# A change to a kernel

A Trainium2 kernel in Tile. Each change is traced through the code before it is run; then its result is given, and at the end why.

## The inputs

From the reference program:

~~~python
kernel_name = 'mk_adj_preln_d4_adj_64_1405c8'
~~~

The reference program's inputs, by name, type and shape:

~~~text
x: float32 [8, 2048, 64]
adj: float32 [2048, 2048]
L0_gnn_embedding: float32 [2048, 16]
L0_gnn_weight: float32 [16, 3, 64, 64]
L0_gnn_bias: float32 [16, 64]
L1_gnn_intervention_value: float32 [1, 64]
L1_gnn_W1: float32 [64, 128]
L1_gnn_b1: float32 [64]
L1_gnn_W2: float32 [64, 64]
L1_gnn_b2: float32 [64]
L2_gnn_w_nl: float32 [64, 2]
L2_gnn_b_nl: float32 [64]
L2_gnn_w_out: float32 [64, 64]
L2_gnn_b_out: float32 [64]
L3_gnn_a: float32 [128, 1]
~~~

## The kernel

This version passes the check below. Parts that the changes do not touch are left out, as marked.

~~~python
from contextlib import ExitStack, nullcontext
import concourse.bass as bass
import concourse.tile as tile
from concourse import mybir
from concourse.masks import make_identity
from concourse._compat import with_exitstack
F32 = mybir.dt.float32
F32R = mybir.dt.float32r
BF16 = mybir.dt.bfloat16
I32 = mybir.dt.int32
U8 = mybir.dt.uint8
U16 = mybir.dt.uint16
# ... lines 13 to 18 left out
INV_SQRT2 = 2.0 ** -0.5
KR, QE, CAP = 80.0, 50.0, 26.0
def kernel_body(tc: tile.TileContext, *args):
    nc = tc.nc
    with tc.tile_pool(name="flagp", bufs=1) as flagp:
        flag = flagp.tile([1, 1], I32, name="flag")
        last = uniform_path(tc, flag, *args)
# ... lines 26 to 50 left out
):
    nc = tc.nc
    P = 128
    B, N, C = x.shape
    NP = B // 2
    NCH = N // P
    NB = N // 512
    D, K = weight.shape[0], weight.shape[1]
    DG = 512 // C
    G2 = 2 * NCH
    dram = ctx.enter_context(tc.tile_pool(name="dram", bufs=1, space=bass.MemoryType.DRAM))
    pro, prx = ExitStack(), ExitStack()
    psums = [pro.enter_context(tc.tile_pool(name="psump", bufs=1, space=bass.MemoryType.PSUM))]
    consts = ctx.enter_context(tc.tile_pool(name="consts", bufs=1))
# ... lines 65 to 75 stand in the diff
        dram.tile([NB, 2, P, 512], U16, name=f"hp{layer}_{p}") for p in range(NP)
    ] for layer in range(2)]
    def bank(tag, name):
        return psums[-1].tile([P, 512], F32, tag=tag, name=name)
    def keep_warm(tag, times):
        warm = bank(tag, "warm")
        for _ in range(times):
            nc.tensor.matmul(warm[:, :P], ones, ones, start=True, stop=True)
    def block(tag, name, bufs):
        return work.tile([P, 4, 2 * C], F32, tag=tag, name=name, bufs=bufs)
# ... lines 86 to 95 left out
    def part(nb):
        return slice(4 * nb, 4 * nb + 4)
    def rows_of(a, m):
        return a.rearrange("(b p t) n -> b t p n", p=P, t=4)[m // 4, m % 4]
# ... lines 100 to 103 left out
    def nodes(acc):
        return acc.rearrange("p j f -> p (j f)").rearrange("p (e j c) -> p j e c", e=2, c=C)
    def load_x(layer, p, nb, queue=nc.sync):
        acc = block("acc", f"acc_{layer}_{p}_{nb}", 2)
        fill_x(acc, layer, p, nb, queue)
        return acc
    def fill_x(acc, layer, p, nb, queue=nc.sync):
        if layer == 0:
# ... lines 112 to 118 stand in the diff
        return t.bitcast(U16)
    def store_planes(h, layer, p, nb):
        pl = bits(block("sq", f"pl_{layer}_{p}_{nb}", 1).rearrange("p t f -> p (t f)"))
        hv = bits(h.rearrange("p t f -> p (t f)")).rearrange("p (q s) -> p s q", s=2)
        pl = pl.rearrange("p (s q) -> p s q", s=2)
        for s in range(2):
            nc.scalar.copy(pl[:, s], hv[:, s])
        nc.gpsimd.dma_start(hp[layer][p][nb].rearrange("s p q -> p s q"), pl)
    splits = []
    def split_next():
# ... lines 129 to 135 stand in the diff
                pt[:, s],
                hp[layer][p][nb, s].rearrange("p (t f) -> (p t) f", t=4),
                transpose=True,
            )
        return pt
    def join_planes(pt, out):
        ov = bits(out).rearrange("f (t n s) -> f s t n", t=4, s=2)
        for s in range(2):
            nc.scalar.copy(ov[:, s], pt[:, s].rearrange("f (n t) -> f t n", t=4))
        return out
    def load_crow(nb, name, tag="crow"):
        t = work.tile([P, 512], F32, tag=tag, name=f"crow_{name}", bufs=2)
        nc.sync.dma_start(t, crowD[:, nb * 512:(nb + 1) * 512].to_broadcast([P, 512]))
        return t
# ... lines 150 to 157 left out
    squares, lows, stored, products = [], [], [], []
    ahead = []
# ... lines 160 to 163 left out
        nc.vector.tensor_reduce(each(mean), nodes(xt), axis=AX.X, op=ALU.add)
# ... lines 165 to 178 left out
        powers.append(nc.gpsimd.tensor_tensor(rstd, var, mhalf, op=ALU.pow))
# ... lines 180 to 186 left out
    def norm_relu(xt, name, done, out_=None):
        n = norm_stages(xt, name, done, out_)
        next(n)
        pending.append([n, 2])
    def go_on():
        with tc.issue_after(ahead.pop().ins) if ahead else nullcontext():
            for e in list(pending):
                next(e[0])
                e[1] -= 1
                if e[1] == 0:
                    pending.remove(e)
        if lastp:
            split_next()
        ahead.clear()
        if later:
            later.pop(0)()
    def all_done():
        while pending:
# ... lines 205 to 212 stand in the diff
        copies.append(nc.scalar.copy(Hv, src))
        def rest():
            lows.append(nc.vector.tensor_tensor(Lv, src, Hv.bitcast(F32), op=ALU.subtract))
        rest() if later is None else later.append(rest)
        return Hq, Lq
    def scaled(ps, out, crow):
        crow, to = (a.rearrange("p (t q) -> p t q", t=4) for a in (crow, out))
# ... lines 220 to 224 left out
    def product(hl, nb, name, out, crow, fill={}, tag="mm"):
        ps = bank(tag, f"bv_{name}")
        chunks(ps, hl, nb, range(NCH), fill)
        return scaled(ps, out, crow)
    def chunks(ps, hl, nb, ms, fill={}):
# ... lines 230 to 236 stand in the diff
                fill[m]()
    def transposed(src, name):
        pt = psums[-1].tile([P, 4, P], F32, tag="tr", name=f"pt_{name}")
        for t in range(4):
            nc.tensor.transpose(pt[:, t, :], src(t), ident)
        return pt
    def to_feat(h, out, name):
        pt = transposed(lambda t: h[:, t, :], name)
        nc.scalar.copy(out, pt.rearrange("p t n -> p (t n)"))
# ... lines 246 to 255 stand in the diff
                also(z)
            stored.append(
# ... lines 258 to 269 stand in the diff
    x01, loads = [], []
    def load_x01(queue):
        p, nb = norm_order[len(x01)]
        nm = f"x_{p}_{nb}"
        if p == 1:
            t = term(1, nm).rearrange("p (j f) -> p j f", j=4)
        else:
            t = block("acc" if nb < 2 else "crow", nm, 2)
# ... lines 278 to 285 stand in the diff
            tensor=adj.tensor, offset=adj.offset + 4 * q * (P * N + P),
            ap=[[N, P], [P * N + P, 4], [1, P]],
        )))
    def make_cols(q):
        for t in range(4):
            nc.vector.scalar_tensor_tensor(
                dg[q][:, t, :], dg[q][:, t, :], 1.0, ident,
# ... lines 293 to 304 stand in the diff
            with tc.issue_after(order[-1].ins):
                f(i)
            order.append(loads[-1])
    def behind_a(f, made):
        with tc.issue_after(chain_a[-1].ins) if chain_a else nullcontext():
            f()
        chain_a.append(made[-1])
# ... lines 312 to 318 stand in the diff
    def make_crow(nb):
        pg = transposed(lambda t: cols[:, 4 * nb + t, :].to_broadcast([P, P]), f"c_{nb}")
        tag = "crow" if nb < 2 else "acc"
        crow = work.tile([P, 512], F32, tag=tag, name=f"crow_{nb}", bufs=2)
        nc.vector.tensor_copy(
            crow.rearrange("p (t q) -> p t q", t=4),
# ... lines 325 to 330 left out
    dg = [spare("HL"[q % 2], f"dg_{q}").rearrange("p (j n) -> p j n", j=4) for q in range(NB)]
# ... lines 332 to 359 left out
    def bias_products(last):
        for g in range(2):
# ... lines 362 to 365 left out
            nc.gpsimd.dma_start(
                biasD[:, 8 * g:8 * g + 8, :], bnb[g].rearrange("p (j c) -> p j c", c=C)
            )
# ... lines 369 to 391 stand in the diff
    def behind_v(f):
        with tc.issue_after(chain_v[-1].ins) if chain_v else nullcontext():
            f()
    def low():
        behind_v(rests.pop(0))
# ... lines 397 to 399 left out
        p, nb = norm_order[k]
# ... lines 401 to 419 left out
        stage(k, 2)
    def step(p, m, banks):
# ... lines 422 to 428 stand in the diff
    banks = [[bank(f"b{4 * p + nb}", f"bv_{p}_{nb}a") for nb in range(4 - p)] for p in range(2)]
    keep_warm("tr", 34)
    for _ in range(2):
# ... lines 432 to 436 left out
    with tc.issue_after(order[-1].ins):
        order.append(make_mask())
    for i in range(2):
# ... lines 440 to 450 stand in the diff
    low()
    stage(1, 2)
    plan = {
        1: ((row, 5), (xb, 4), (row, 6)), 2: ((xb, 5), (row, 7), (load_emb, 0)),
# ... lines 455 to 461 stand in the diff
    for m in range(NCH):
        if m == 12:
# ... lines 464 to 484 left out
        last = step(0, m, banks[0])
        if m > 0:
            with tc.issue_after(last.ins):
                last = step(1, m - 1, banks[1])
        if m > 13:
            with tc.issue_after(last.ins):
                for nb in (0, 1) if m == 14 else (2, 3):
# ... lines 492 to 513 stand in the diff
    for m in range(NCH):
        if m in (2, 7, 12):
# ... lines 516 to 533 stand in the diff
            t.rearrange("p (b c) -> p b c", b=2),
            bass.AP(tensor=src.tensor, offset=src.offset, ap=[[0, P], [0, 2], [1, C]]),
        )
# ... lines 537 to 548 stand in the diff
        col(b1[:, None], 1, "b1c", b1c)
        b2c = col(b2[:, None], 1, "b2c")
        bnl = col(b_nl[:, None], 1, "bnl")
        wn = col(w_nl, 2, "wnl")
        ws = consts.tile([P, 1], F32, name="wsum")
        raw = block("z", "wz0", 3)
# ... lines 555 to 563 left out
        ps = psums[-1].tile([P, 4, P], F32, tag="tr", name="wP")
        b2b, bnb = b2c.to_broadcast([P, P]), bnl.to_broadcast([P, P])
        pairs = ((raw[:, 2], tr[:, 0]), (raw[:, 2], tr[:, 1]), (b2b, tr[:, 1]), (bnb, tr[:, 3]))
        for i, (lhsT, rhs) in enumerate(pairs):
            nc.tensor.matmul(ps[:, i, :], lhsT, rhs, start=True, stop=True)
        nc.vector.tensor_copy(pr, ps)
        p1 = bank("tr", "wb1s")
        nc.tensor.matmul(p1[:, :1], tr[:, 0], b2c, start=True, stop=True)
# ... lines 572 to 580 stand in the diff
        nc.gpsimd.dma_start(wD[:, 4:8], pr)
        yield
    w1e = consts.tile([P, P], F32, name="w1e")
    ivt = consts.tile([P, 1], F32, name="ivt")
# ... lines 585 to 587 left out
        return lastp[0].tile([P, 512], F32, tag="fm", name=name, bufs=4)
    two = (slice(0, C), slice(C, P))
    mapped = []
    def back_two(fTs, wmat, name):
        ps = psums[-1].tile([P, 2, 512], F32, tag="big", name=f"bn_{name}")
# ... lines 593 to 604 left out
        ps = bank("mm", f"bn_{name}").rearrange("p (t f) -> p t f", t=4)
# ... lines 606 to 611 left out
    def begin_next(n, q):
        if n >= len(items):
            return
        layer, p = items[n]
        nm = f"{layer}_{p}_{q}"
        hl, gT = ops.setdefault(n, ([], []))
# ... lines 618 to 624 stand in the diff
            nc.scalar.copy(gT[0][:, 0:1], ivt)
    def first_operand(q):
        hl, gT = ops[0]
        hl.append(halves(back_whole(gT[q], w1e, f"u_{q}"), f"u_{q}"))
# ... lines 629 to 634 left out
    def rows4(r, times=4):
        return r.rearrange("p (b c) -> p b c", b=2)[:, None].to_broadcast([P, times, 2, C])
    def store_h(z, p, nb):
        nc.gpsimd.dma_start(hs[p][:, part(nb), :], z)
    def keep(p, nb, acc, name, more, store=store_h):
# ... lines 640 to 784 stand in the diff
        if len(tested) == NCH * NB:
            return
        i, q = divmod(len(tested), NB)
        rows, part_ = slice(i * P, (i + 1) * P), slice(q * 512, (q + 1) * 512)
        st = lastp[0].tile([P, 512], F32, name="st", bufs=3)
        nc.sync.dma_start(st, adj[rows, part_])
        mt = lastp[0].tile([P, 512], BF16, name="mt", bufs=3)
        nc.sync.dma_start(mt, MD[part_, rows], transpose=True)
# ... lines 793 to 795 left out
        st, mt = tested[k]
# ... lines 797 to 813 left out
    def step1(n, p, st, hl, gT):
        last = st == 2
        nm = f"1_{p}_{st}"
# ... lines 817 to 861 left out
        other = n > 0 and st == 0
        fill = {}
# ... lines 864 to 874 left out
        chunks(ps0, hl, 0, halves_of[1])
        scale(ps0, 0)
        add(0)
        go_on()
        chunks(ps1, hl, 1, halves_of[1])
# ... lines 880 to 885 stand in the diff
            fill = {5: lambda: begin_next(n + 1, 0), 11: lambda: begin_next(n + 1, 1)}
        chunks(ps2, hl, 2, range(NCH), fill)
# ... lines 888 to 892 left out
        fill = {}
        if last and n + 1 < NP:
            fill = {6: lambda: begin_next(n + 1, 2), 9: lambda: halve_two(n + 1, 0)}
        elif last:
            fill = {
                4: lambda: (begin_next(n + 1, 0), begin_next(n + 1, 1)),
                12: lambda: begin_next(n + 1, 2),
            }
        ps3 = sums_of(3)
        chunks(ps3, hl, 3, range(NCH), fill)
# ... lines 903 to 908 stand in the diff
        carry.append(put_off)
        return hl_new, g_new
    def layer1(n, p):
        hl, gT = ops[n]
        for st in range(3):
            hl, gT = step1(n, p, st, hl, gT)
# ... lines 915 to 921 left out
    def finish2(g, count=1):
# ... lines 923 to 938 left out
        p, nb = divmod(g, NB)
# ... lines 940 to 971 left out
        for nb in range(NB):
# ... lines 973 to 983 left out
        hl, _ = ops[n]
# ... lines 985 to 995 left out
        for nb in range(NB):
# ... lines 997 to 1014 left out
            e = lastp[0].tile([P, 512], F32, tag="st", name=f"e_{nm}", bufs=3)
# ... lines 1016 to 1023 left out
    for _ in range(3):
        test_load()
    for n, (layer, p) in enumerate(items):
# ... lines 1027 to 1050 left out
):
    nc = tc.nc
    P = 128
    B, N, C = x.shape
    NP = B // 2
    NCH = N // P
    NB = N // 512
    D, K = weight.shape[0], weight.shape[1]
    DG = 512 // C
    G2 = 2 * NCH
    consts = ctx.enter_context(tc.tile_pool(name="g_consts", bufs=1))
    adjp = ctx.enter_context(tc.tile_pool(name="g_adjp", bufs=1))
    work = ctx.enter_context(tc.tile_pool(name="g_work", bufs=2))
    small = ctx.enter_context(tc.tile_pool(name="g_small", bufs=2))
    dram = ctx.enter_context(tc.tile_pool(name="g_dram", bufs=1, space=bass.MemoryType.DRAM))
    psum = ctx.enter_context(tc.tile_pool(name="g_psum", bufs=2, space=bass.MemoryType.PSUM))
    adjT = adjp.tile([P, NB, NCH, 512], F32, name="adjT")
    xs = [dram.tile([P, NCH, 2 * C], F32, name=f"g_xs{p}") for p in range(NP)]
    def node_tile(name):
        return work.tile([P, NCH, 2 * C], F32, tag="nm", name=name)
    def feat_tile(name):
        return work.tile([P, N], F32, tag="fm", name=name)
    def blk(tag, name, parts=P):
        return work.tile([parts, 512], F32, tag=tag, name=name)
    def bank(tag, name):
        return psum.tile([P, 512], F32, tag=tag, name=name)
# ... lines 1077 to 1082 left out
    def load_x(layer, p):
        xt = work.tile([P, NCH, 2 * C], F32, tag="x", name=f"x_{layer}_{p}")
        if layer == 0:
            for bb in range(2):
                nc.sync.dma_start(
                    xt[:, :, bb * C:(bb + 1) * C], x[2 * p + bb].rearrange("(j p) c -> p j c", p=P)
                )
        else:
            nc.sync.dma_start(xt, xs[p])
        return xt
# ... lines 1093 to 1104 left out
    def norm_relu(xt, name, pad=0):
        if pad:
            h = work.tile([P, NCH, 2, C + pad], F32, tag="nm", name=f"h_{name}")
            hg = h.rearrange("p j b c -> p (j b) c")[:, :, :C]
        else:
            h = node_tile(f"h_{name}")
            hg = groups(h)
        mean = small.tile([P, G2], F32, name="mean")
        nc.vector.tensor_reduce(mean, groups(xt), axis=AX.X, op=ALU.add)
        nc.vector.tensor_scalar(mean, mean, 1.0 / C, None, op0=ALU.mult)
        nc.vector.tensor_tensor(hg, groups(xt), spread(mean, C), op=ALU.subtract)
        var = small.tile([P, G2], F32, name="var")
        for q in range(4):
            sq = blk("blkb", f"sq_{name}_{q}")
            nc.scalar.activation(sq.rearrange("p (g c) -> p g c", c=C), hg[:, 8 * q:8 * q + 8, :], AF.Square)
            nc.vector.tensor_reduce(
                var[:, 8 * q:8 * q + 8], sq.rearrange("p (g c) -> p g c", c=C), axis=AX.X, op=ALU.add
            )
        nc.vector.tensor_scalar(var, var, 1.0 / C, EPS, op0=ALU.mult, op1=ALU.add)
        rstd = small.tile([P, G2], F32, name="rstd")
        nc.gpsimd.tensor_tensor(rstd, var, mhalf, op=ALU.pow)
        nc.vector.scalar_tensor_tensor(
            hg, hg, 0.0, spread(rstd, C), op0=ALU.max, op1=ALU.mult
        )
        return h
    def adj_mm(v, nb, name):
        ps = bank("mm", f"av_{name}_{nb}")
# ... lines 1132 to 1134 left out
    def to_feat(v, name):
        vT = feat_tile(f"T_{name}")
        for nb in range(NB):
            ps = bank("tr", f"tf_{name}_{nb}")
            for t in range(4):
                nc.tensor.transpose(ps[:, t * P:(t + 1) * P], v[:, 4 * nb + t, :], ident)
            nc.scalar.copy(vT[:, nb * 512:(nb + 1) * 512], ps)
        return vT
    x_next = load_x(0, 0)
    l0 = ExitStack()
    l0p = l0.enter_context(tc.tile_pool(name="g_l0p", bufs=1))
    emb = l0p.tile([P, NCH, D], F32, name="emb")
# ... lines 1147 to 1165 left out
    wt = l0p.tile([P, K, D * C], F32, name="wt")
    for k in range(K):
        for hf in range(2):
# ... lines 1169 to 1189 left out
    def two_halves(src, width, name, pool=None):
        t = (pool or consts).tile([P, width], F32, name=name)
        for hf in range(2):
            nc.sync.dma_start(t[hf * C:(hf + 1) * C, :], src)
        return t
    def row(src, reps, name, pool=None):
        t = (pool or consts).tile([P, reps, C], F32, name=name)
        nc.sync.dma_start(t, bass.AP(tensor=src.tensor, offset=src.offset, ap=[[0, P], [0, reps], [1, C]]))
        return t
    def block_diag_T(src, name, pool=None):
        st = blk("blka", f"st_{name}", C)
        for hf in range(2):
            nc.sync.dma_start(st[:, hf * C:(hf + 1) * C], src)
        ps = bank("tr", f"ps_{name}")
# ... lines 1204 to 1206 left out
        for hf in range(2):
# ... lines 1208 to 1218 left out
        for hf in range(2):
# ... lines 1220 to 1226 left out
        ps = bank("tr", "ps_r1e")
# ... lines 1228 to 1233 left out
        ps = bank("tr", "ps_b1s")
# ... lines 1235 to 1239 left out
        for hf in range(2):
# ... lines 1241 to 1248 left out
        wn = two_halves(w_nl, 2, "wnl", pool)
        ws = pool.tile([P, 1], F32, name="wsum")
        nc.vector.tensor_scalar(wn, wn, INV_SQRT2, None, op0=ALU.mult)
# ... lines 1252 to 1254 left out
        nm = f"0_{p}"
        t1T = feat_tile(f"t1T_{p}")
        t1 = node_tile(f"t1_{p}")
        for nb in range(NB):
# ... lines 1259 to 1270 left out
        t0T = to_feat(h, nm)
# ... lines 1272 to 1277 left out
        for nb in range(NB):
# ... lines 1279 to 1288 left out
                    y = psum.tile([P, 2, 512], F32, tag="big", name=f"y_{p}_{j}_{dg}")
# ... lines 1290 to 1304 left out
        ps = psum.tile([P, 4, 2 * C], F32, tag="big", name=f"bn_{name}")
# ... lines 1306 to 1314 left out
        steps = 3
# ... lines 1316 to 1318 left out
        for nb in range(NB):
# ... lines 1320 to 1354 left out
        for nb in range(NB):
# ... lines 1356 to 1364 left out
        for nb in range(NB):
# ... lines 1366 to 1396 left out
        E = l3p.tile([P, NCH, 2], F32, name="E")
# ... lines 1398 to 1401 left out
        nc.scalar.activation(E, s2, AF.Exp, bias=qe_col)
# ... lines 1403 to 1408 left out
        nc.vector.tensor_tensor(hg, hg, spread(Ef, C), op=ALU.mult)
# ... lines 1410 to 1413 left out
        for bb in range(2):
# ... lines 1415 to 1425 left out
                acc = psum.tile([P, 2, 512], F32, tag="big", name=f"acc_{p}_{bb}_{n2}")
# ... lines 1427 to 1450 left out
            po = psum.tile([P, 4, P], F32, tag="mm", name=f"po_{nm}")
# ... lines 1452 to 1478 left out
    nxt = {}
    nxt["x"] = x_next
    nxt["h"] = norm_relu(x_next, "0_0")
    for n in range(4 * NP):
        layer, p = n // NP, n % NP
# ... lines 1484 to 1486 left out
        if layer == 3 and p == 0:
            l3p = l3.enter_context(tc.tile_pool(name="g_l3p", bufs=2))
# ... lines 1489 to 1518 left out
def kernel(**inputs):
# ... lines 1520 to 1526 left out
    for name in _INS:
        a = _np.ascontiguousarray(inputs[name])
        arrays[f"in_{name}_dram"] = a
        args.append(nc.dram_tensor(f"in_{name}_dram", a.shape, _mybir.dt.from_np(a.dtype), kind="ExternalInput").ap())
    for i, (shape, dtype) in enumerate(_OUTS):
        dt = _mybir.dt.from_np(_np.dtype(dtype))
        args.append(nc.dram_tensor(f"out_{i}_dram", shape, dt, kind="ExternalOutput").ap())
# ... lines 1534 to 1538 left out
~~~

## The check

Each version is built for the chip and then run in the instruction-level simulator with its race detector on. The run must end, and the outputs must be finite and agree with the reference within bounds. A version can fail by a data race, a semaphore race, a deadlock, NaN or inf, wrong values, a read of memory that it has not written, or a refusal by the build. The simulator fills memory that was never written with NaN and refuses most reads of bytes that still belong to an earlier tile. Tile gives a tile its slot at its first write; tiles of one tag take their slots in the order in which the code first writes them, while other ready work may be reordered; a deadlock over slots is found when the kernel is built. The race detector takes semaphore waits and drains, with what follows from them, as order. Queue order serves between TensorE's matmuls and transposes, except in the row-tile case below; on another engine it does not order a compute instruction's write after an earlier compute instruction's read, whatever the distance. It also counts as data races, when nothing orders them, two engines on one PSUM bank and 32-partition quadrant, reads included; two matmuls from different row tiles of one tiling mode into one bank and quadrant; and two Pool instructions in which different Q7 cores both read or both write the same 16 partitions, the cores being counted from each operand's start partition. A wait on an engine's compute instruction covers its earlier compute instructions. Most reads of SBUF or PSUM bytes last written under another tensor's name are refused, padding included.

## Change 1, to the kernel above

~~~diff
--- before.py
+++ after.py
@@ -65,11 +65,22 @@
     adjp = ctx.enter_context(tc.tile_pool(name="adjp", bufs=1))
     small = ctx.enter_context(tc.tile_pool(name="small", bufs=2))
     work = ctx.enter_context(tc.tile_pool(name="work", bufs=2))
-    BT = adjp.tile([P, NCH, N], F32R, name="BT")
+    rights, mids = [ExitStack()], []
+    sums_ = rights[0].enter_context(tc.tile_pool(name="adjh", bufs=1, side="right"))
+    BTs = [
+        (sums_ if g else adjp).tile([P, 4, N], F32R, name=f"BT_{g}") for g in range(NCH // 4)
+    ]
+    def bt(m):
+        return BTs[m // 4][:, m % 4]
+    def btf(m):
+        return BTs[m // 4].bitcast(F32)[:, m % 4]
     xs = [dram.tile([P, NCH, 2 * C], F32, name=f"xs{p}") for p in range(NP)]
     hs = [dram.tile([P, NCH, 2 * C], F32, name=f"hs{p}") for p in range(NP)]
     crowD = dram.tile([1, N], F32, name="crowD")
     biasD = dram.tile([P, NCH, C], F32, name="biasD")
+    TD = [dram.tile([K, C, 4, 2, B, C], F32, name=f"TD{nb}") for nb in range(NB)]
+    yD = [dram.tile([4, 2 * B, C, C], F32, name=f"yD{nb}") for nb in range(NB)]
+    embD = dram.tile([P, N], F32, name="embD")
     t1D = dram.tile([P, N], F32, name="t1D")
     MD = dram.tile([N, N], BF16, name="MD")
     hp = [[
@@ -112,7 +123,7 @@
             return queue.dma_start(runs(acc), runs_of(x, p, nb))
         return queue.dma_start(acc, xs[p][:, part(nb), :])
     def load_h(p, nb, name, pool):
-        t = pool.tile([P, 4, 2 * C], F32, tag="hb", name=f"hb_{name}", bufs=2 if lastp else 3)
+        t = pool.tile([P, 4, 2 * C], F32, tag="hb", name=f"hb_{name}", bufs=hbufs[-1])
         (nc.sync if lastp else nc.scalar).dma_start(t, hs[p][:, part(nb), :])
         return t
     def bits(t):
@@ -129,7 +140,7 @@
         if splits:
             splits.pop(0)()
     def load_planes(layer, p, nb, pool):
-        t = pool.tile([P, 512], F32, tag="hb", name=f"pt_{layer}_{p}_{nb}", bufs=2 if lastp else 3)
+        t = pool.tile([P, 512], F32, tag="hb", name=f"pt_{layer}_{p}_{nb}", bufs=hbufs[-1])
         pt = bits(t).rearrange("f (s n) -> f s n", s=2)
         for s in range(2):
             nc.sync.dma_start(
@@ -205,8 +216,9 @@
             go_on()
     copies = []
     lastp = []
+    hbufs = [3]
     def halves(src, name, pool=None, later=None):
-        pool, bufs = (work, 6) if pool is None else (pool, 4)
+        pool, bufs = (mids[-1], 6) if pool is None else (pool, 4)
         Hq = pool.tile([P, 4, 2 * C], F32R, tag="H", name=f"H_{name}", bufs=bufs)
         Lq = pool.tile([P, 4, 2 * C], F32R, tag="L", name=f"L_{name}", bufs=bufs)
         Hv, Lv = (split(a) if len(src.shape) == 4 else a for a in (Hq, Lq))
@@ -230,7 +242,7 @@
         for m in ms:
             for i in range(2):
                 nc.tensor.matmul(
-                    ps, hl[m // 4][i][:, m % 4, :], BT[:, m, nb * 512:(nb + 1) * 512],
+                    ps, hl[m // 4][i][:, m % 4, :], bt(m)[:, nb * 512:(nb + 1) * 512],
                     start=(m == 0 and i == 0), stop=(m == NCH - 1 and i == 1),
                 )
             if m in fill:
@@ -246,10 +258,16 @@
         return out
     l0 = ExitStack()
     l0t = ctx.enter_context(tc.tile_pool(name="l0t", bufs=1))
-    l0f = []
     def term(k, name):
-        pool = l0t if k == 1 else l0f[0]
-        return pool.tile([P, 512], F32, tag=f"t{k}", name=name, bufs=(2, 4, 1)[k])
+        if k == 1:
+            return l0t.tile([P, 512], F32, tag="t1", name=name, bufs=4)
+        return l0q.tile([P, 512], F32, tag="tf", name=name, bufs=3)
+    def store_t(k, p, nb, t):
+        for e in range(2):
+            nc.sync.dma_start(
+                TD[nb][k, :, :, :, 2 * p + e, :].rearrange("i t h q -> i (t h) q"),
+                t[e * C:(e + 1) * C, :].rearrange("i (f q) -> i f q", q=C),
+            )
     def norm_0(p, nb, also=None, xt=None):
         def done(z):
             if also is not None:
@@ -258,12 +276,24 @@
                 (nc.gpsimd if xt is None else nc.scalar).dma_start(hs[p][:, part(nb), :], z)
             )
             if xt is None:
-                splits.append(lambda: store_planes(z, 0, p, nb))
+                splits.append(lambda: planed(z, p, nb))
         if xt is not None:
             return norm_stages(xt, f"0_{p}_{nb}", done, None)
-        norm_relu(load_x(0, p, nb), f"0_{p}_{nb}", done)
+        acc = load_x(0, p, nb)
+        norm_relu(acc, f"0_{p}_{nb}", done)
+        add_bias(acc, p, nb)
+    def add_bias(acc, p, nb):
+        bn = l0q.tile([P, 4, C], F32, name="bn", bufs=2)
+        nc.sync.dma_start(bn, biasD[:, part(nb), :])
+        nc.gpsimd.tensor_tensor(
+            nodes(acc), nodes(acc), bn[:, :, None, :].to_broadcast([P, 4, 2, C]), op=ALU.add
+        )
+        kept.append(nc.gpsimd.dma_start(xs[p][:, part(nb), :], acc))
     l0p = l0.enter_context(tc.tile_pool(name="l0p", bufs=1))
-    wt = l0p.tile([P, K, D * C], F32, name="wt")
+    wg = l0p.tile([P, D, K * C], F32, name="wg")
+    hlp = ExitStack()
+    mids.append(hlp.enter_context(tc.tile_pool(name="hlp", bufs=1)))
+    chain, kept = [], []
     prox = prx.enter_context(tc.tile_pool(name="prox", bufs=1))
     emb = consts.tile([P, NCH, D], F32, name="emb")
     norm_order = tuple((p, nb) for nb in range(NB) for p in range(2))
@@ -278,8 +308,7 @@
         loads.append(fill_x(t, 0, p, nb, queue))
         x01.append(t)
     def spare(tag, name):
-        return work.tile([P, 512], F32, tag=tag, name=name, bufs=6)
-    BTf = BT.bitcast(F32)
+        return mids[-1].tile([P, 512], F32, tag=tag, name=name, bufs=6)
     cols = consts.tile([P, NCH, 1], F32, name="cols")
     def load_dg(q):
         loads.append(nc.gpsimd.dma_start(dg[q], bass.AP(
@@ -293,12 +322,7 @@
                 op0=ALU.mult, op1=ALU.mult, accum_out=cols[:, 4 * q + t, :],
             )
     def load_adj(m):
-        loads.append(nc.gpsimd.dma_start(BT[:, m, :], rows_of(adj, m)))
-    def load_wt(k):
-        loads.append(nc.gpsimd.dma_start(
-            wt[:C, k, :].rearrange("i (d o) -> i d o", d=D),
-            weight[:, k].rearrange("d i o -> i d o"),
-        ))
+        loads.append(nc.gpsimd.dma_start(bt(m), rows_of(adj, m)))
     def pool_loads(behind, what):
         order.append(behind)
         for f, i in what:
@@ -312,7 +336,7 @@
     def sign(m):
         def half(hf):
             part_ = slice(hf * (N // 2), (hf + 1) * (N // 2))
-            signs.append(nc.scalar.activation(BT[:, m, part_], BTf[:, m, part_], AF.Sign))
+            signs.append(nc.scalar.activation(bt(m)[:, part_], btf(m)[:, part_], AF.Sign))
         for hf in range(2):
             behind_a(lambda: half(hf), signs)
     crows = []
@@ -369,23 +393,6 @@
     def back(src, p, nb):
         pt = transposed(lambda t: src[:, t * P:(t + 1) * P], f"t1_{p}_{nb}")
         return halves(pt, f"t1_{p}_{nb}")
-    def term1(p, hl, behind):
-        t1T, hl1 = [], []
-        def go_back(nb):
-            hl1.append(back(t1T[nb], p, nb))
-        for nb in range(NB):
-            nm = f"0_{p}_{nb}a"
-            t1T.append(product(
-                hl, nb, nm, term(1, f"t1T_{nm}"), load_crow(nb, nm),
-                fill={8: lambda: go_back(2)} if nb == 3 else {},
-            ))
-            if nb in (1, 2):
-                go_back(nb - 1)
-            go_on()
-            split_next()
-            behind(nb)
-        go_back(3)
-        return t1T, hl1
     hls = ([], [])
     rests = []
     chain_v, chain_a, signs = [], [], []
@@ -422,7 +429,7 @@
         for i in range(2):
             for nb, ps in enumerate(banks):
                 last = nc.tensor.matmul(
-                    ps, hls[p][m // 4][i][:, m % 4, :], BT[:, m, nb * 512:(nb + 1) * 512],
+                    ps, hls[p][m // 4][i][:, m % 4, :], bt(m)[:, nb * 512:(nb + 1) * 512],
                     start=(m == 0 and i == 0), stop=(m == NCH - 1 and i == 1),
                 )
         return last
@@ -440,11 +447,11 @@
         stage(0, i)
         stage(1, i)
     behind_a(lambda: signs.append(nc.scalar.activation(
-        BT[:, 0, :N // 2], BTf[:, 0, :N // 2], AF.Sign
+        bt(0)[:, :N // 2], btf(0)[:, :N // 2], AF.Sign
     )), signs)
     stage(0, 2)
     behind_v(lambda: signs.append(nc.vector.tensor_scalar(
-        BT[:, 0, N // 2:], BTf[:, 0, N // 2:], 0.0, None, op0=ALU.is_gt
+        bt(0)[:, N // 2:], btf(0)[:, N // 2:], 0.0, None, op0=ALU.is_gt
     )))
     chain_v.append(signs[-1])
     sign(1)
@@ -455,7 +462,7 @@
         3: ((row, 8), (row, 9)), 4: ((xb, 6), (row, 10), (row, 11), (load_bias, 0)),
         5: ((xb, 7), (row, 12), (row, 13)),
         6: ((row, 14), (dia, 0), (dia, 1), (row, 15), (dia, 2), (dia, 3)),
-        7: tuple((load_wt, i) for i in range(K)),
+        7: (),
     }
     with tc.issue_after(order[-1].ins):
         pool_loads(powers[1], plan[1])
@@ -492,22 +499,20 @@
                     make_crow(nb)
     with tc.issue_after(last.ins):
         step(1, NCH - 1, banks[1])
-    for k in range(K):
-        wt_load = nc.sync.dma_start(wt[C:, k, :], wt[:C, k, :])
     t1T, hl1 = [], []
     for nb in range(NB):
         t1T.append(scaled(banks[0][nb], term(1, f"t1T_0_0_{nb}"), crows[nb]))
+        store_t(1, 0, nb, t1T[nb])
     def to_t1D(ps, nb):
         tx = work.tile([P, 512], F32, tag="z", name=f"t1T_0_1_{nb}a", bufs=3)
         scaled(ps, tx, crows[nb])
         nc.gpsimd.dma_start(t1D[:, nb * 512:(nb + 1) * 512], tx)
+        store_t(1, 1, nb, tx)
     def go_back(nb):
         hl1.append(back(t1T[nb], 0, nb))
     go_back(0)
     for nb in range(3):
         to_t1D(banks[1][nb], nb)
-    h_first = spare("H", "h_first").rearrange("p (j f) -> p j f", j=4)
-    nc.sync.dma_start(h_first, hs[0][:, part(0), :])
     nm = "0_1_3a"
     tx = work.tile([P, 512], F32, tag="z", name=f"t1T_{nm}", bufs=3)
     ps = bank("b1", f"bv_{nm}")
@@ -516,18 +521,21 @@
             go_back(1 + m // 5)
         for i in range(2):
             nc.tensor.matmul(
-                ps, hls[1][m // 4][i][:, m % 4, :], BT[:, m, 3 * 512:],
+                ps, hls[1][m // 4][i][:, m % 4, :], bt(m)[:, 3 * 512:],
                 start=(m == 0 and i == 0), stop=(m == NCH - 1 and i == 1),
             )
     scaled(ps, tx, crows[3])
     nc.gpsimd.dma_start(t1D[:, 3 * 512:], tx)
-    with tc.issue_after(lows[-1].ins):
-        nc.vector.tensor_tensor(wt[:, 0, :], wt[:, 0, :], wt[:, 2, :], op=ALU.subtract)
-        nc.vector.tensor_scalar(wt[:, 2, :], wt[:, 2, :], 2.0, None, op0=ALU.mult)
+    store_t(1, 1, 3, tx)
     ahead.clear()
     prx.close()
-    l0f.append(l0.enter_context(tc.tile_pool(name="l0f", bufs=1)))
-    l0q = l0.enter_context(tc.tile_pool(name="l0q", bufs=1))
+    pro.close()
+    tip = ExitStack()
+    psums.append(tip.enter_context(tc.tile_pool(
+        name="psumt", bufs=2, space=bass.MemoryType.PSUM, reuse_waits="tile"
+    )))
+    l0s = ExitStack()
+    l0q = l0s.enter_context(tc.tile_pool(name="l0q", bufs=1))
     wD = dram.tile([P, 8, P], F32, name="wD")
     def fill_row(t, src):
         nc.sync.dma_start(
@@ -537,12 +545,10 @@
     def col(src, width, name, t=None):
         t = consts.tile([P, width], F32, name=name) if t is None else t
         for hf in range(2):
-            with tc.issue_after(wt_load.ins):
-                nc.sync.dma_start(t[hf * C:(hf + 1) * C, :], src)
+            nc.sync.dma_start(t[hf * C:(hf + 1) * C, :], src)
         return t
-    b2r = l0q.tile([P, C], F32, name="b2r")
-    with tc.issue_after(wt_load.ins):
-        nc.sync.dma_start(b2r, b2[None, :].to_broadcast([P, C]))
+    b2r = consts.tile([P, C], F32, name="b2r")
+    nc.sync.dma_start(b2r, b2[None, :].to_broadcast([P, C]))
     b1c = consts.tile([P, 1], F32, name="b1c")
     b1s = consts.tile([P, 1], F32, name="b1s")
     def make_weights():
@@ -572,9 +578,8 @@
         nc.vector.tensor_tensor(b1s, p1[:, :1], b1c, op=ALU.add)
         fill_row(raw[:, 0, :], b_out)
         nc.vector.tensor_tensor(pr[:, 3, :], pr[:, 3, :], raw[:, 0, :], op=ALU.add)
-        with tc.issue_after(chain[-1].ins):
-            nc.vector.tensor_scalar(wn, wn, INV_SQRT2, None, op0=ALU.mult)
-            nc.vector.tensor_tensor(ws, wn[:, 0:1], wn[:, 1:2], op=ALU.add)
+        nc.vector.tensor_scalar(wn, wn, INV_SQRT2, None, op0=ALU.mult)
+        nc.vector.tensor_tensor(ws, wn[:, 0:1], wn[:, 1:2], op=ALU.add)
         nc.vector.tensor_scalar(tr[:, 3, :], tr[:, 3, :], ws, None, op0=ALU.mult)
         col(iv.rearrange("o c -> c o"), 1, "ivt", ivt)
         nc.gpsimd.dma_start(wD[:, 0:4], tr)
@@ -618,7 +623,7 @@
         if layer == 2:
             hl.append(halves(load_h(p, q, nm, lastp[0]), nm))
             return
-        pt = load_planes(1, p, q, lastp[0] if n else l0q)
+        pt = load_planes(1, p, q, lastp[0] if lastp else typ)
         with tc.issue_after(relus[-1].ins) if relus else nullcontext():
             gT.append(join_planes(pt, feat(0, f"gT_{nm}")))
         if q == 0:
@@ -640,145 +645,283 @@
         norm_relu(acc, name, lambda z: store(z, p, nb))
         nc.gpsimd.tensor_tensor(nodes(acc), nodes(acc), more, op=ALU.add)
         kept.append(nc.gpsimd.dma_start(xs[p][:, part(nb), :], acc))
-    chain, kept = [], []
-    def node_weights(p, nb, terms, between):
-        acc = load_x(0, p, nb)
-        bn = l0q.tile([P, 4, C], F32, name="bn", bufs=2)
-        nc.sync.dma_start(bn, biasD[:, part(nb), :])
-        odd = l0q.tile([P, 4, 2 * C], F32, name="odd")
-        av, ov = nodes(acc), nodes(odd)
-        for t in range(4):
-            ts = slice(t * P, (t + 1) * P)
-            for dg in range(D // DG):
-                y = psums[-1].tile([P, 2, 512], F32, tag="big", name=f"y_{p}_{nb}_{t}_{dg}")
-                for k in range(K):
-                    for bb in range(2):
-                        hs_ = slice(bb * C, (bb + 1) * C)
-                        nc.tensor.matmul(
-                            y[:, bb, :], terms[k][hs_, ts], wt[hs_, k, dg * 512:(dg + 1) * 512],
-                            start=(k == 0), stop=(k == K - 1),
+    ready, t0s = [], []
+    def planed(z, p, nb):
+        store_planes(z, 0, p, nb)
+        ready.append((p, nb))
+    def restage(p, q):
+        h = block("z", f"h_{p}_{q}", 3)
+        nc.sync.dma_start(h, hs[p][:, part(q), :])
+        splits.append(lambda: planed(h, p, q))
+    def fetch_t0():
+        if ready:
+            p, nb = ready.pop(0)
+            t0s.append((load_planes(0, p, nb, l0q), p, nb))
+    def turn_t0():
+        if t0s:
+            pt, p, nb = t0s.pop(0)
+            store_t(0, p, nb, join_planes(pt, term(0, f"t0T_{p}_{nb}")))
+    def make_emb(nb):
+        e4 = term(0, f"e4_{nb}").rearrange("p (t r d) -> p t r d", t=4, r=4)
+        nc.gpsimd.memset(e4, 0.0)
+        for r in range(4):
+            nc.gpsimd.tensor_copy(e4[:, :, r, :D], emb[:, part(nb), :])
+        et = term(0, f"et_{nb}")
+        pt = transposed(lambda t: e4[:, t].rearrange("p r d -> p (r d)"), f"e_{nb}")
+        nc.scalar.copy(et, pt.rearrange("p t n -> p (t n)"))
+        nc.sync.dma_start(embD[:, nb * 512:(nb + 1) * 512], et)
+    def make_wg(hf):
+        ih = slice(hf * (C // 2), (hf + 1) * (C // 2))
+        raw = []
+        for k in range(K):
+            t = term(0, f"wr_{hf}_{k}")
+            nc.gpsimd.memset(t, 0.0)
+            for r in range(4):
+                nc.sync.dma_start(
+                    t[32 * r:32 * r + D, :].rearrange("d (i o) -> d i o", o=D),
+                    weight[:, k, ih, D * r:D * r + D],
+                )
+            raw.append(t.rearrange("d (i o) -> d o i", o=D))
+        def to(k):
+            return wg[:, :, k * C + hf * (C // 2):k * C + (hf + 1) * (C // 2)]
+        nc.vector.tensor_tensor(to(0), raw[0], raw[2], op=ALU.subtract)
+        nc.vector.tensor_copy(to(1), raw[1])
+        nc.vector.tensor_scalar(to(2), raw[2], 2.0, None, op0=ALU.mult)
+    def source(kind, p, q):
+        if kind == "b":
+            t = l0q.tile([P, 512], F32, tag="hb", name=f"t1b_{q}", bufs=hbufs[-1])
+            nc.scalar.dma_start(t, t1D[:, q * 512:(q + 1) * 512])
+            return lambda: back(t, p, q)
+        h = load_h(p, q, f"0_{p}_{q}", l0q)
+        return lambda: halves(h, f"0_{p}_{q}")
+    steps = make_weights()
+    rounds = [("b", 0), ("b", 1), ("a", 2), ("b", 2), ("a", 3), ("b", 3)]
+    hl = hl1
+    for n, (kind, p) in enumerate(rounds):
+        after = rounds[n + 1] if n + 1 < len(rounds) else None
+        own = kind == "a"
+        nxt, srcs, t1T = [], {}, []
+        for nb in range(NB):
+            i = 4 * n + nb
+            nm = f"0_{p}_{nb}{kind}"
+            split_next()
+            if i < 8:
+                norm_0(2 + i // 4, nb)
+            elif i < 16:
+                restage(i // 4 - 2, nb)
+                acc = load_x(0, i // 4 - 2, nb)
+                add_bias(acc, i // 4 - 2, nb)
+            elif i < 20:
+                make_emb(nb)
+            elif i < 22:
+                make_wg(i - 20)
+            if i in (18, 20):
+                next(steps)
+            fetch_t0()
+            crow = load_crow(nb, nm)
+            if after and not own and nb < 3:
+                srcs[nb] = source(*after, nb)
+            fill = {4: turn_t0}
+            def make(q, src):
+                return lambda: nxt.append(src[q]())
+            def turn(q, tiles, p):
+                return lambda: nxt.append(back(tiles[q], p, q))
+            if own and nb > 0:
+                fill[8] = turn(nb - 1, t1T, p)
+            elif after and not own:
+                if nb in (1, 2):
+                    fill[8] = make(nb - 1, srcs)
+                elif nb == 3:
+                    srcs[3] = source(*after, 3)
+                    fill[6] = make(2, srcs)
+                    fill[10] = make(3, srcs)
+            if kind == "b" and nb == 0 and n and rounds[n - 1][0] == "a":
+                fill[2] = late
+            t = product(hl, nb, nm, term(1 if own else 2, f"t{2 - own}T_{nm}"), crow, fill=fill)
+            store_t(1 if own else 2, p, nb, t)
+            if own:
+                t1T.append(t)
+            go_on()
+            go_on()
+            if i < NCH:
+                nc.gpsimd.dma_start(rows_of(MD, i), btf(i))
+        if own:
+            def late(nxt=nxt, t1T=t1T, p=p):
+                nxt.append(back(t1T[3], p, 3))
+        if after:
+            hl = nxt
+    while splits or ready or t0s:
+        split_next()
+        fetch_t0()
+        turn_t0()
+    l0s.close()
+    hlp.close()
+    mids.pop()
+    rights.pop().close()
+    tip.close()
+    psums.pop()
+    wps = ExitStack()
+    wp = wps.enter_context(tc.tile_pool(name="wp", bufs=1, side="right", reuse_waits="tile"))
+    typs = ExitStack()
+    typ = typs.enter_context(tc.tile_pool(name="typ", bufs=1, reuse_waits="tile"))
+    pys = ExitStack()
+    psy = pys.enter_context(tc.tile_pool(
+        name="psumy", bufs=2, space=bass.MemoryType.PSUM, reuse_waits="tile"
+    ))
+    hbufs.append(2)
+    tts = [typ.tile([P, 2, 2 * B, C], F32, name=f"tt_{i}") for i in range(2)]
+    t2s = [typ.tile([P, 2 * B, C], F32, name=f"t2_{i}") for i in range(2)]
+    for tt, t2 in zip(tts, t2s):
+        for hf in range(2):
+            other = slice(B * (1 - hf), B * (2 - hf))
+            nc.gpsimd.memset(tt[:, hf, other, :], 0.0)
+            nc.gpsimd.memset(t2[hf * C:(hf + 1) * C, other, :], 0.0)
+    es_, ws_ = {}, {}
+    def load_group(g):
+        nb, t = divmod(g, 4)
+        own = [slice(B * hf, B * hf + B) for hf in range(2)]
+        es_[g] = typ.tile([P, P], F32, tag="E", name=f"E_{g}", bufs=2)
+        nc.sync.dma_start(es_[g], embD[:, g * P:(g + 1) * P])
+        rows = TD[nb].rearrange("k i t h b q -> (k i) t h b q")
+        for hf in range(2):
+            nc.sync.dma_start(tts[g % 2][:, hf, own[hf], :], rows[:P, t, hf])
+        for hf in range(2):
+            nc.sync.dma_start(
+                t2s[g % 2][hf * C:(hf + 1) * C, own[hf], :], rows[P:, t, hf]
+            )
+    steps_y = []
+    def in_turn():
+        return tc.issue_after(steps_y[-1].ins) if steps_y else nullcontext()
+    def make_w(g, i):
+        if i == 0:
+            ws_[g] = (
+                wp.tile([P, P, C], F32, tag="w1", name=f"w1_{g}", bufs=2),
+                wp.tile([P, C, C], F32, tag="w2", name=f"w2_{g}", bufs=2),
+            )
+        e = es_[g]
+        ps = [psy.tile([P, 2, 512], F32, tag="gen", name=f"gen_{g}_{i}_{h}", bufs=3) for h in range(2)]
+        with in_turn():
+            if i < 4:
+                w = ws_[g][0]
+                per = 4
+                for o in range(4):
+                    for r in range(4):
+                        rs = slice(32 * r, 32 * r + D)
+                        last = nc.tensor.matmul(
+                            ps[r // 2][:, r % 2, o * P:(o + 1) * P],
+                            wg[rs, 4 * i + o, :P], e[rs, :], start=True, stop=True,
                         )
-                for d in range(DG):
-                    e = dg * DG + d
-                    yd, ec = y[:, :, d * C:(d + 1) * C], emb[:, 4 * nb + t, e:e + 1]
-                    xj = (av, ov)[d % 2][:, t]
-                    old = xj if e != 1 else bn[:, t, None, :].to_broadcast([P, 2, C])
-                    last = nc.vector.scalar_tensor_tensor(
-                        xj, yd, ec, old, op0=ALU.mult, op1=ALU.add
+                at = 4 * i
+            else:
+                w = ws_[g][1]
+                per = 8
+                for o in range(8):
+                    for c in range(2):
+                        for r in range(4):
+                            rs = slice(32 * r, 32 * r + D)
+                            last = nc.tensor.matmul(
+                                ps[r // 2][two[c], r % 2, o * C:(o + 1) * C],
+                                wg[rs, 8 * (i - 4) + o, P:], e[rs, two[c]], start=True, stop=True,
+                            )
+                at = 8 * (i - 4)
+        steps_y.append(last)
+        for h in range(2):
+            to = w.rearrange("p n (r o) -> p r n o", r=4)[:, 2 * h:2 * h + 2, :, at:at + per]
+            src = ps[h].rearrange("p r (o n) -> p r n o", o=per)
+            if h == 0:
+                nc.vector.tensor_copy(to, src)
+            else:
+                nc.scalar.copy(to, src)
+    yps = {}
+    def apply_w(g, u):
+        bk, s_ = divmod(u, 8)
+        if s_ == 0:
+            yps[g, bk] = psy.tile([P, 512], F32, tag="yb", name=f"yb_{g}_{bk}")
+        w1_, w2_ = ws_[g]
+        tt, t2 = tts[g % 2], t2s[g % 2]
+        with in_turn():
+            for m in range(3):
+                for j in range(4):
+                    x_ = 32 * bk + 8 * j + s_
+                    lhsT = (tt[:, 0, :, x_], tt[:, 1, :, x_], t2[:, :, x_])[m]
+                    rhs = (w1_[:, x_, :], w1_[:, C + x_, :], w2_[:, x_, :])[m]
+                    last = nc.tensor.matmul(
+                        yps[g, bk][32 * j:32 * j + 2 * B, s_ * C:(s_ + 1) * C], lhsT, rhs,
+                        start=(m == 0), stop=(m == 2),
                     )
-            ahead.append(last)
-            chain.append(last)
-            go_on()
-            between(nb, t)
-        nc.vector.tensor_tensor(acc, acc, odd, op=ALU.add)
+        steps_y.append(last)
+        if s_ == 7:
+            nb, t = divmod(g, 4)
+            ys = typ.tile([P, 512], F32, tag="ys", name=f"ys_{g}_{bk}", bufs=2)
+            if bk == 0:
+                nc.scalar.copy(ys, yps[g, bk])
+            else:
+                nc.vector.tensor_copy(ys, yps[g, bk])
+            for j in range(4):
+                at = 32 * bk + 8 * j
+                nc.sync.dma_start(
+                    yD[nb][t, :, at:at + 8, :].rearrange("b q o -> b (q o)"),
+                    ys[32 * j:32 * j + 2 * B, :],
+                )
+    def x1_block(p, nb):
+        acc = load_x(1, p, nb)
+        yt = block("z", f"yt_{p}_{nb}", 3)
+        yv = yt.rearrange("p j f -> p (j f)").rearrange("p (e t c) -> p e t c", e=2, t=4)
+        for hf in range(2):
+            for e in range(2):
+                nc.sync.dma_start(
+                    yv[hf * C:(hf + 1) * C, e],
+                    yD[nb][:, B * hf + 2 * p + e, :, :].rearrange("t q c -> q t c"),
+                )
+        nc.vector.tensor_tensor(acc, acc, yt, op=ALU.add)
         keep(p, nb, acc, f"1_{p}_{nb}", b2r[:, None, None].to_broadcast([P, 4, 2, C]),
              lambda z, p, nb: splits.append(lambda: store_planes(z, 1, p, nb)))
-    first_t0, restaged = [], []
-    def restage():
-        p, q = divmod(len(restaged) + 1, NB)
-        if p < 2:
-            h = block("z", f"h_{p}_{q}", 3)
-            restaged.append(nc.sync.dma_start(h, hs[p][:, part(q), :]))
-            splits.append(lambda: store_planes(h, 0, p, q))
-    for p in range(NP):
-        hl_next, t1T_next = [], []
-        loaded = {}
-        def load_next(q):
-            nm = f"0_{p + 1}_{q}"
-            if p == 0:
-                loaded[q] = l0q.tile([P, 512], F32, tag="hb", name=f"t1b_{nm}", bufs=3)
-                nc.scalar.dma_start(loaded[q], t1D[:, q * 512:(q + 1) * 512])
-            elif p + 1 < NP:
-                loaded[q] = load_h(p + 1, q, nm, l0q)
-        def halve_next(q):
-            if q in loaded:
-                src = loaded.pop(q)
-                with tc.issue_after(chain[-1].ins):
-                    hl_next.append(
-                        back(src, 1, q) if p == 0 else halves(src, f"0_{p + 1}_{q}")
-                    )
-        def between(nb, t):
-            if t == 2 and ahead_t0:
-                join_planes(*ahead_t0)
-            with tc.issue_after(chain[-1].ins), tc.issue_after(copies[-1].ins):
+    load_group(0)
+    for i in range(6):
+        make_w(0, i)
+    for g in range(NCH):
+        if g + 1 < NCH:
+            load_group(g + 1)
+        u = 0
+        for i, count in enumerate((3, 3, 2, 3, 3, 2)):
+            if g + 1 < NCH:
+                make_w(g + 1, i)
+            for _ in range(count):
+                apply_w(g, u)
+                u += 1
+            if i % 2:
                 split_next()
-            if t == 0 and 4 * p + nb + 1 < 4 * NP:
-                at = divmod(4 * p + nb + 1, NB)
-                ahead_t0.extend((load_planes(0, *at, l0q), term(0, "t0T_%d_%d" % at)))
-            if t == 1 and p == 0:
-                restage()
-            if p + 1 == NP and t == 3 and nb > 1:
-                begin_next(0, 3 * (nb - 2))
-            if 4 * p + nb + 1 == 4 * NP:
-                if t == 0:
-                    begin_next(0, 2)
-                if t < 3:
-                    first_operand(t)
-            elif nb == 2 and t == 1:
-                halve_next(0)
-            elif nb == 3:
-                halve_next(t + 1)
-                if t == 0:
-                    load_next(3)
-        def reload_t1(q):
-            t = term(1, f"t1T_0_1_{q}")
-            nc.sync.dma_start(t, t1D[:, q * 512:(q + 1) * 512])
-            t1T_next.append(t)
-        if p > 1:
-            steps = make_weights()
-            def behind(nb):
-                if p + 1 < NP:
-                    norm_0(p + 1, nb)
-                elif nb in (0, 2):
-                    next(steps)
-            t1T, hl1 = term1(p, hl, behind)
-        for nb in range(NB):
-            nm = f"0_{p}_{nb}b"
-            crow = load_crow(nb, nm)
-            t2T = product(
-                hl1, nb, nm, term(2, f"t2T_{nm}"), crow,
-                fill={5: lambda: first_t0.append(
-                    to_feat(h_first, term(0, "t0T_0_0"), "0_0_0")
-                )} if p + nb == 0 else {},
-                tag="mm" if p + nb else "b6",
-            )
-            if p + nb == 0:
-                t0T = first_t0[0]
-            go_on()
-            ahead_t0 = []
-            if p + nb == 0:
-                pro.close()
-                psums.append(ctx.enter_context(
-                    tc.tile_pool(name="psum", bufs=2, space=bass.MemoryType.PSUM)
-                ))
-            if p == 0:
-                restage()
-            if nb == 3:
-                load_next(2)
-            if 4 * p + nb + 1 == 4 * NP:
-                begin_next(0, 1)
-            node_weights(p, nb, (t0T, t1T[nb], t2T), between)
-            t0T = ahead_t0[-1] if ahead_t0 else None
-            if nb in (1, 2):
-                load_next(nb - 1)
-            with tc.issue_after(kept[-1].ins):
-                m = 4 * p + nb
-                nc.gpsimd.dma_start(rows_of(MD, m), BTf[:, m, :])
-            if p == 0:
-                reload_t1(nb)
-                norm_0(2, nb)
-        if p == 0:
-            hl1, t1T = hl_next, t1T_next
-        else:
-            hl = hl_next
-    while splits:
-        split_next()
+                go_on()
+        if g % 4 == 3:
+            x1_block(0, g // 4)
+        if g % 4 == 2 and g > 4:
+            begin_next(0, g // 4 - 1)
+    typs.close()
+    hbufs[-1] = 2
+    wps.close()
     l0.close()
+    pys.close()
+    rights.append(ExitStack())
+    hi2 = rights[0].enter_context(tc.tile_pool(name="adjr", bufs=1, side="right", reuse_waits="tile"))
+    BTs[1:] = [hi2.tile([P, 4, N], F32R, name=f"BTr_{g}") for g in range(1, NCH // 4)]
+    for m in range(4, NCH):
+        nc.gpsimd.dma_start(bt(m), rows_of(MD, m))
+    ctx.enter_context(rights[0])
+    psums.append(ctx.enter_context(tc.tile_pool(
+        name="psum", bufs=2, space=bass.MemoryType.PSUM, reuse_waits="tile"
+    )))
+    mids.append(ctx.enter_context(tc.tile_pool(name="hlq", bufs=1, reuse_waits="tile")))
     lastw = ctx.enter_context(tc.tile_pool(name="lastw", bufs=1))
     wl = lastw.tile([P, 8, P], F32, name="wl")
     nc.sync.dma_start(wl, wD)
     w1vT, w1eT, w2T, wos, w1v2, w1e2, r1e, rbo = (wl[:, i, :] for i in range(8))
     lastp.append(ctx.enter_context(tc.tile_pool(name="lastp", bufs=1)))
+    all_done()
+    while splits:
+        split_next()
+    for q in range(3):
+        first_operand(q)
+    begin_next(0, 3)
     bad = lastp[0].tile([P, NCH, NB], F32, name="bad")
     tested = []
     def test_load():
@@ -880,6 +1023,8 @@
         scale(ps1, 1)
         add(1)
         go_on()
+        if st < 2 and n + 1 < NP:
+            x1_block(p + 1, 2 * st)
         ps2 = sums_of(2)
         fill = {}
         if last and n + 1 < NP:
@@ -903,6 +1048,8 @@
         scale(ps3, 3)
         add(3)
         go_on()
+        if st < 2 and n + 1 < NP:
+            x1_block(p + 1, 2 * st + 1)
         def put_off():
             ps = maps_two(2)
             return lambda: finish_two(2, ps)
~~~

### Trace

1. Hunks in order.
- BT splits into `BT_0` (adjp) and `BT_1..3` (right-side `adjh`), with accessors `bt`/`btf`. New DRAM tiles are TD, yD and embD.
- `hb` takes its depth from `hbufs[-1]`. `halves` and `spare` move to `mids[-1]` (tags H and L, 6 slots).
- `term` gives `t1` 4 slots and `tf` 3 slots. `store_t`, `add_bias` and `wg` are added; `wt`, `load_wt` and `term1` go.
- The PSUM sequence becomes psump, psumt, psumy, psum.
- A loop of six rounds replaces `node_weights`. It is followed by `make_emb`, `make_wg`, `load_group`, `make_w`, `apply_w` and `x1_block`.
- `bt(4..15)` is reloaded from MD, and `x1_block` calls enter `step1`.

2. Sizes. `rounds` names p up to 3 and `norm_0(2 + i // 4, nb)` covers p=2,3, while `NP = B // 2`; so B=8 and `2 * B` is 16. With NCH=16 (sixteen `g` trips, four blocks), N=2048. C=64 follows from `two` and from the two-element 128-wide blocks. `make_wg` covers C outputs with four pieces of D, so D=16.

3. Pool order. On the left, hlp opens, prox opens and closes, and l0q opens; `l0s.close()` then `hlp.close()` is last-in first-out. typ opens above l0p, and `typs.close()` comes before `l0.close()`. On the right, adjh closes before wp opens, and wp closes before adjr opens. The order is consistent. The full SBUF total cannot be formed because several tiles are left out. Large known parts during the w phase are w1 64 KiB, w2 32 KiB, BT_0 32 KiB, tt 16 KiB, t2 8 KiB and wg 12 KiB, which is 164 KiB of about 208 KiB. No refusal follows from that.

4. H and L slots: do four live operands plus the next ones exceed 6? In round "a", `fill[8]` makes next block 0 at nb=1, block 1 at nb=2 and block 2 at nb=3. The seventh H is written after m=8 of the last product, and block 0 of `hl` had its last reader at m=3. The fourth comes through `late` at m=2 of the next round, before m=12 needs `hl[3]`. In round "b", the copies at m=6 and m=10 of nb=3 follow m=3 and m=7. The slots suffice without a cycle.

5. `hb` with 3 slots. At nb=2 of a "b" round the new plane takes a slot after the nb=1 plane was turned at m=4, and `src2` follows `src0`, which was consumed at m=8 of nb=1. At nb=3 `src1` has already gone. No cycle appears.

6. `make_wg`: are the partition gaps 32r+16..32r+31 filled? `nc.gpsimd.memset(t, 0.0)` writes the whole tile before the four DMAs, so the full-partition `to(k)` copies read written bytes. `make_emb` likewise zeroes all of `e4` first. Both gaps close.

7. Generator matmuls. Row tile r reads `wg[rs, ...]` with rs starting at 32r and writes `ps[r // 2][:, r % 2, ...]`. That is one bank per row tile: r=0,1 are the two banks of `ps[0]`, r=2,3 those of `ps[1]`. The Trainium skill's page on PSUM forbids two row tiles in one bank at once; here each has its own. On rotation through 3 slots, a bank used by r=0 can later serve r=2. The evacuating `tensor_copy` or `scalar.copy` lies in between, as a reader that Tile makes the new writer wait for. For i≥4, c=0 and c=1 write partitions 0–63 and 64–127, together all 128. Columns written are 4×128 or 8×64, which is 512, so the read of `ps[h]` is covered. PSUM totals 3×2 banks for gen plus 2 for yb, which is 8.

8. `apply_w`, g=0, u=0: bk=0, s_=0, and a fresh `yb_0_0` [128,512] is taken. For m=0..2 and j=0..3, lhsT is for instance `tt[:, 0, :, x_]`, shape [128,16], and rhs is `w1_[:, x_, :]`, shape [128,64]. The destination is `yps[g, bk][32 * j:32 * j + 2 * B, s_ * C:(s_ + 1) * C]`. With 2B=16 this is partitions 0–15, 32–47, 64–79 and 96–111. Each group's three matmuls stay in one quadrant, and no other group of that quadrant opens in between, so the `start` flags are sound. Columns 0..511 are filled at u=7, on those 64 partitions only.

9. Evacuation at s_=7: `nc.scalar.copy(ys, yps[g, bk])` for bk=0, and `nc.vector.tensor_copy(ys, yps[g, bk])` for bk=1. Both operands are whole tiles of 128 partitions. Who writes partitions 16–31, 48–63, 80–95 and 112–127 of `yb_0_0`? The search covers every use of `yps`: only the matmul above. There is no memset of yb, and the memsets in this phase are on tt and t2. Could a matmul fill its whole quadrant? The Trainium skill's PSUM page says that on inactive partitions of a written quadrant the bit is set but the data is left untouched. Nothing closes the question there.

10. What do those bytes hold? psump's tags b0..b6 and tr span eight banks, and psumt then reused part of them for `mm` and `tr` tiles, for example `bv_…` and `pt_…`. yb therefore sits on banks last written under other names, or, failing that, on bytes never written. The later DMA takes only `ys[32 * j:32 * j + 2 * B, :]`, so the stale values would not reach yD. The copy has read them by then, and a copy's read of bytes last written under another tensor's name is refused, padding included. The same happens for every g and bk, on any schedule.

11. Remaining places. The loop before `load_group` zeroes the `other` halves of tt and t2 once, and the DMAs of `load_group` fill `own`, so every tt and t2 column has a writer. The `ys` DMAs into yD use x_ = 32bk+8j+s_, matching `at:at + 8`; `x1_block` reads back by q and half consistently. The signs go to MD as bf16 for i=0..15 and return through Pool-queue casts, which only that queue may do. Every xs block is written: p=2,3 for i<8 through `norm_0`, p=0,1 for i in 8..15.

12. `begin_next(0, 0)` at g=6 reads hp[1][0][0]. `x1_block(0, 0)` at g=3 is followed by go_on three times in g=4, and its plane store is issued by the `split_next` of i=5 there, which is early enough. The `in_turn()` chain only follows the TensorE order in which the code issues.

13. Weighing. Pools, slots, banks and dependencies trace clean as far as printed; the SBUF total stays unproved. The one fault that follows from printed lines is certain on every schedule: the full 128-partition copy of yb when only 16 partitions per quadrant were written. It is met at g=0, u=7, after a build that shows no refusal. The forecast is a refused read of bytes that still hold another tile's data.

Verdict before the run: it reads memory that it has not written, or goes out of bounds (chance of passing: 20 in 100).

### Result

The version read memory that it had not written, or went out of bounds.

~~~text
RuntimeError: Attempt to read data for psum tensor yb_0_0_2766 (id: 78) accessed memory that's potentially conflicting with
  - bv_1_2a_152 (line 90, id: 7)
~~~

## Trying a fix

Step 9 found this: the whole-tile evacuation of `yb_0_0` reads 16 unwritten partitions per quadrant, still owned by `bv_1_2a` (id 7, line 90). Only DMA-read rows need copying. Separately, Pool's `t2` memset at partition 64 puts other Q7 cores on partitions `tt`'s memsets write; it moves to VectorE.

~~~diff
--- before.py
+++ after.py
@@ -776,5 +776,5 @@
             other = slice(B * (1 - hf), B * (2 - hf))
             nc.gpsimd.memset(tt[:, hf, other, :], 0.0)
-            nc.gpsimd.memset(t2[hf * C:(hf + 1) * C, other, :], 0.0)
+            nc.vector.memset(t2[hf * C:(hf + 1) * C, other, :], 0.0)
     es_, ws_ = {}, {}
     def load_group(g):
@@ -854,9 +854,10 @@
             nb, t = divmod(g, 4)
             ys = typ.tile([P, 512], F32, tag="ys", name=f"ys_{g}_{bk}", bufs=2)
-            if bk == 0:
-                nc.scalar.copy(ys, yps[g, bk])
-            else:
-                nc.vector.tensor_copy(ys, yps[g, bk])
             for j in range(4):
+                js = slice(32 * j, 32 * j + 2 * B)
+                if bk == 0:
+                    nc.scalar.copy(ys[js, :], yps[g, bk][js, :])
+                else:
+                    nc.vector.tensor_copy(ys[js, :], yps[g, bk][js, :])
                 at = 32 * bk + 8 * j
                 nc.sync.dma_start(
~~~

Each copy now covers exactly the 16 partitions of one quadrant that the matmuls wrote in all 512 columns, and each `yD` DMA reads those same rows of `ys`. No space is added, only three more copies per bank. The VectorE memset removes the Pool core overlap. The stop came at the first group, so later phases, including the reload of `BT` and the left-out lines, are unrun and may hide another fault. Chance of passing: 66 in 100.

The patched version passed the check.

The run confirms that copying the written rows removes the refused read; the patched version was not run on a chip. It cures the fault and adds no order, but one whole-tile copy per bank becomes four. What reaches `yD` is unchanged. The `t2` memset hunk, which moves Pool work to VectorE, is not proven: no message reported it and no run tested it alone.

## Why change 1 failed

The check's rule decides: most reads of bytes last written under another tensor's name are refused, padding included, and this copy's read is one of them. Before the change, `node_weights` used 128-column slices `terms[k][hs_, ts]` as lhsT, so each `y` bank was written on all partitions. On a chip the surplus read should do no harm: the copy works partition by partition, and the DMA takes only `ys[32 * j:32 * j + 2 * B, :]`. This was not run.

The trace in hindsight. Steps 8 to 10 decided it and hold: 16 of 32 partitions written per quadrant, a whole-tile copy, no other writer of `yb`. Recounted, 4×16 = 64 written partitions, 164 KiB in step 3 and eight PSUM banks in step 7 agree with the code.

Step 10 left the earlier owner open between psump and psumt; the message settles it as psump's `b6`. The refusal came at run time, so the build went through, which settles the space total that step 3 left unproved. The patched version keeps the pools, slots and TensorE order, so its pass also bears out, for the simulator, steps 4, 5, 7, 11 and 12. Step 12's timing rested on `norm_stages`, most of whose lines are left out.

Step 1 misplaces `make_emb` and `make_wg`: both are defined before the loop of six rounds and are called inside it, at `i` from 16 to 21, and do not follow it. This did not touch the verdict.

No step weighed the Pool memsets of `tt` and `t2` against each other, so step 13 called the dependencies clean without a ground for these. Counted from the start partition, cores 4 to 7 write partitions 64–127 of `tt`, and cores 0 to 3 write the same partitions of `t2`. The failing run stopped on the PSUM read and reported nothing on them.

To carry over. When the matmuls leave part of a PSUM tile unwritten, as outputs of 16 partitions at 32-partition offsets do here, compare the partitions and columns written with those that the evacuating copy reads, even if a later DMA drops the gaps.
